# A change to a kernel

A Trainium2 kernel in raw Bass. Each change is traced through the code before it is run; then its result is given, and at the end why.

## The inputs

From the reference program:

~~~python
kernel_name = 'mk_prb_d1_jaxref_r8_7db5b9'
~~~

The reference program's inputs, by name, type and shape:

~~~text
L0_attn_hidden_states: float32 [16, 256, 256]
L0_attn_w_dkv: float32 [128, 256]
L0_attn_w_q: float32 [256, 256]
L0_attn_w_uk: float32 [256, 128]
L0_attn_w_uv: float32 [256, 128]
L0_attn_w_o: float32 [256, 256]
L0_ffn_gate_w: float32 [16, 256]
L0_ffn_expert_gate_up: float32 [16, 352, 256]
L0_ffn_expert_down: float32 [16, 256, 176]
L0_ffn_shared_gate_up: float32 [1408, 256]
L0_ffn_shared_down: float32 [256, 704]
L0_ffn_shared_gate_vec: float32 [1, 256]
~~~

## The kernel

This version passes the check below. Parts that the changes do not touch are left out, as marked.

~~~python
from contextlib import ExitStack
import numpy as np
import concourse.bass as bass
from concourse import mybir
F32 = mybir.dt.float32
F16 = mybir.dt.float16
BF16 = mybir.dt.bfloat16
U32 = mybir.dt.uint32
I32 = mybir.dt.int32
ALU = mybir.AluOpType
ACT = mybir.ActivationFunctionType
AX_X = mybir.AxisListType.X
P = 128
B, S, H = 16, 256, 256
TOK = B * S
HEADS, HD, KV = 16, 16, 128
E, TOPK, I, SI = 16, 4, 176, 704
KC = H // P
GT = 512
NG = TOK // GT
TT = GT // P
BG = GT // S
NF = -(-SI // P)
TILES = TOK // P
SLOT_TILES = (TOK * TOPK + E * (P - 1)) // P
U = 4
SLOT_TILES = -(-SLOT_TILES // U) * U
NR = E + 1
EPS = 1e-5
NEWTON = 4
LN_STEPS = 4 + 3 * NEWTON
GU = 2 * I
EW = KC * GU + 2 * H
FW = 2 * KC * P + H
W_F = E * EW
W_Q = W_F + NF * FW
W_DKV = W_Q + KC * H
W_UKV = W_DKV + KC * KV
W_O = W_UKV + 2 * H
W_R = W_O + KC * H
RPAD = 32
W_ALL = W_R + KC * RPAD
CH = 2 * FW
SMALL = [(W_ALL - CH, CH), (W_Q, W_ALL - CH - W_Q)]
SHARED = [(c, CH) for c in range(W_F, W_Q, CH)]
assert NF % 2 == 0 and EW <= CH and len(SMALL) == 2 and E == 2 * NG
XS, WS = 16.0, 256.0
XW = XS * WS
QS = 4.0
SC = QS * QS * HD ** 0.5
PS = 1024.0
SLOPE = 0.0625
NEG = -(2.0 ** 100)
UNITS = 12
QT = S // P
BANK_S, BANK_T, BANK_O, BANK_X = (0, 1, 2), (3, 4), 5, (6, 7)
LAG_T, LAG_LO, LAG_V = 2, 3, 4
def unit(u):
    if u < 4:
        return 0, [2 * (4 * (u // 2) + j) + u % 2 for j in range(4)], 1
    u -= 4
    return 1, [2 * (2 * (u // 2) + j) + u % 2 for j in range(2)], 2
def lagged(n, s, lag):
    if isinstance(n, int) and (n * UNITS + s - lag < 0 or n * UNITS + s - lag >= B * UNITS):
        return None
    return (s - lag) % UNITS
def build(nc, x, wall, ident, mask, auxq, auxk, iota, tri, tids, jrow, out):
    x_v = x.rearrange("(g t p) h -> g p t h", p=P, t=TT)
    xb_v = x.rearrange("(n t p) h -> n p t h", p=P, t=QT)
    out_v = out.rearrange("(g t p) h -> g p t h", p=P, t=TT)
    xn_d = nc.dram_tensor("xn_d", (TOK, H), F32, kind="Internal").ap()
    xn_v = xn_d.rearrange("(g t p) h -> g p t h", p=P, t=TT)
    base_d = nc.dram_tensor("base_d", (B, P, QT * H), F32, kind="Internal").ap()
    ids_d = nc.dram_tensor("ids_d", (P * SLOT_TILES, 1), I32, kind="Internal").ap()
    y_d = nc.dram_tensor("y_d", (SLOT_TILES * P, H), F32, kind="Internal").ap()
    with ExitStack() as ctx:
        def sb(name, shape, dt=F32):
            return ctx.enter_context(nc.sbuf_tensor(name, shape, dt))
        def sem(name):
            return ctx.enter_context(nc.semaphore(name))
        bank = [ctx.enter_context(nc.psum_tensor(f"bank{i}", [P, 512], F32)) for i in range(8)]
        bank16 = [b[:, :].bitcast(F16) for b in bank]
        whi = sb("whi", [P, W_ALL], F16)
        wlo = sb("wlo", [P, W_ALL], F16)
        xhi = sb("xhi", [P, KC, TOK], F16)
        xlo = sb("xlo", [P, KC, TOK], F16)
        idf = sb("idf", [P, P])
        idh = sb("idh", [P, P], F16)
        idb = sb("idb", [P, P], BF16)
        maskb = sb("maskb", [P, P], BF16)
        trih = sb("trih", [P, P], F16)
        onesh = sb("onesh", [P, P], F16)
# ... lines 93 to 98 left out
        place = sb("place", [P, TILES * TOPK], I32)
        ids = sb("ids", [P, SLOT_TILES], I32)
        idp = sb("idp", [P, 2, TOPK + 1], I32)
        texp = sb("texp", [1, SLOT_TILES], I32)
        arena = sb("arena", [P, 17628])
        def view(at, shape, dt=F32):
            n = int(np.prod(shape))
            n32 = n if dt in (F32, I32, U32) else n // 2
            v = arena[:, at:at + n32]
            if dt != F32:
                v = v.bitcast(dt)
            names = "abcd"[:len(shape)]
            if len(shape) > 1:
                v = v.rearrange(f"p ({' '.join(names)}) -> p {' '.join(names)}", **dict(zip(names[1:], shape[1:])))
            return v, at + n32
        xin, a = view(0, [TT, H])
# ... lines 115 to 117 left out
        stage = [stage0, stage1]
# ... lines 119 to 129 left out
        eq, a = view(a, [TILES, E, TOPK], F16)
        msk, a = view(a, [TILES, E], F16)
        e4, a = view(a, [TILES, TOPK])
        tz, a = view(a, [TILES])
        s4, a = view(a, [TILES])
        r4, a = view(a, [TILES])
        cnt, a = view(a, [E], F16)
        nti, a = view(a, [E], I32)
        nth, a = view(a, [E], I32)
        scan0, a = view(a, [2 * E])
        scan1, a = view(a, [2 * E])
        slf, a = view(a, [TILES, E])
        prod, a = view(a, [TILES, E * TOPK])
        slk, a = view(a, [TILES * TOPK])
        pf, a = view(a, [TILES * TOPK])
        ti, a = view(a, [TILES * TOPK], I32)
        jr, a = view(a, [SLOT_TILES])
        ge, a = view(a, [SLOT_TILES, E])
        te, a = view(a, [SLOT_TILES])
        maskf, a = view(a, [P])
        trif, a = view(a, [P])
        xres, a = view(0, [QT, H])
        base, a = view(a, [QT, H])
        qT, a = view(a, [8, 2 * S], F16)
        kT, a = view(a, [8, 2 * S], F16)
# ... lines 155 to 162 left out
        prob, a = view(a, [3, 4, P])
        pthi, a = view(a, [4, 4 * P], F16)
        ptlo, a = view(a, [4, 4 * P], F16)
        onat, a = view(a, [2, QT, H])
        ohi, a = view(a, [KC, S], F16)
        olo, a = view(a, [KC, S], F16)
        xg, a = view(a, [U, H])
        idc, a = view(a, [U], I32)
        xgh, a = view(a, [2, KC * P], F16)
        xgl, a = view(a, [2, KC * P], F16)
        sg, a = view(a, [2, I])
        hx, a = view(a, [2, 2 * P])
        hth, a = view(a, [2, 2 * P], F16)
        htl, a = view(a, [2, 2 * P], F16)
        yb, a = view(a, [U, H])
        baser, a = view(0, [TT, H])
        yout, a = view(a, [TT, H])
        yg, a = view(a, [TT, TOPK, H])
# ... lines 181 to 186 left out
        const_in = sem("const_in")
        w_in = [sem(f"w_in{i}") for i in range(2)]
        whi_done = sem("whi_done")
        small_done = sem("small_done")
        wlo_done = sem("wlo_done")
        prep = sem("prep")
        zero_done = sem("zero_done")
        x_in = sem("x_in")
# ... lines 195 to 201 left out
        rt_ps = sem("rt_ps")
        lg_done = sem("lg_done")
        rt_step = sem("rt_step")
        top_done = sem("top_done")
        e4_done = sem("e4_done")
        pl_step = sem("pl_step")
        cnt_done = sem("cnt_done")
        pos_ps = sem("pos_ps")
        place_done = sem("place_done")
        copy_done = [sem(f"copy_done{i}") for i in range(2)]
        idc_done = sem("idc_done")
        idy_done = sem("idy_done")
        scat = [sem(f"scat{i}") for i in range(2)]
# ... lines 215 to 273 left out
        def cols(off, n, m):
            return whi[:, off + n * m:off + (n + 1) * m], wlo[:, off + n * m:off + (n + 1) * m]
        def link(eng, sem_, base_, ins, n):
            ins.then_inc(sem_, 1)
            eng.wait_ge(sem_, base_ + n)
        def attention(eng, step, extra, drain):
            def batch(n, half):
                for s in range(UNITS):
                    step(n, s, half, extra)
            for s in range(UNITS):
                extra(-1, s, 1)
            batch(0, 0)
            with eng.Fori(0, (B - 2) // 2) as i:
                batch(2 * i + 1, 1)
                batch(2 * i + 2, 0)
            batch(B - 1, 1)
            for s in range(drain):
                step(B, s, 0, lambda n, s, half: None)
            for s in range(UNITS):
                extra(B, s, 0)
        def expert_rounds(eng, steps):
            last = SLOT_TILES // U
            def take(i, u, k):
                n = i * U + u - k
                r = i if u >= k else i - 1
                if steps[k] is None or (isinstance(i, int) and not 0 <= n < SLOT_TILES):
                    return
                steps[k](*((n, (u - k) % U, r) if k == 3 else (n, (u - k) % U)))
# ... lines 302 to 311 left out
        @block.sync
        def _(sp):
            for s, n in ((xs_done, 16), (wlo_done, 2), (o_used, 1), (bs_done, 16),
                         (tx_ps, U), (xgl_done, 2), (h_done, 2), (htl_done, 2), (y_done[0], 1), (y_done[1], 1),
                         *((s, 16) for s in ys_done), (f_done, 2), (d_used, 4), (tok_done, 4), (out_done, 16)):
                sp.sem_inc(s, n)
            for dst, src in ((idf[:, :], ident), (maskf[:, :], mask), (iot[:, :], iota), (trif[:, :], tri),
                             (aux[:, 0], auxq), (aux[:, 1], auxk), (tid[:, :], tids), (jr[0:1, :], jrow)):
                sp.dma_start(dst, src).then_inc(const_in, 16)
            sp.dma_start(xin, x_v[0]).then_inc(x_in, 16)
            for n, (c, m) in enumerate(SMALL):
                sp.dma_start(stage[n][:, 0:m], wall[:, c:c + m]).then_inc(w_in[n], 16)
            sp.wait_ge(small_done, 2)
            def expert_weights(g):
                for u in range(2):
                    sp.wait_ge(wlo_done, 2 * g + u + 1)
                    sp.dma_start(stage[u][:, 0:EW], wall[:, bass.ds((2 * g + u) * EW, EW)]).then_inc(w_in[u], 16)
            with sp.Fori(0, NG - 1) as g:
                expert_weights(g)
                sp.wait_ge(xn_done, g * TT + TT)
                sp.dma_start(xin, x_v[g + 1]).then_inc(x_in, 16)
                sp.dma_start(xn_v[g], xn).then_inc(xs_done, 16)
            expert_weights(NG - 1)
            sp.wait_ge(xn_done, NG * TT)
            sp.dma_start(xn_v[NG - 1], xn).then_inc(xs_done, 16)
            for n, (c, m) in enumerate(SHARED):
                sp.wait_ge(wlo_done, n + 1 + E)
                sp.dma_start(stage[n % 2][:, 0:m], wall[:, c:c + m]).then_inc(w_in[n % 2], 16)
            sp.wait_ge(zero_done, 1)
            sp.dma_start(ids_d.rearrange("(p j) a -> p (j a)", p=P), ids[:, :]).then_inc(zero_done, 16)
            sp.wait_ge(xs_done, 16 * NG + 16)
            sp.wait_ge(place_done, 2)
            sp.dma_start(xres, xb_v[0]).then_inc(xres_in, 16)
            with sp.Fori(0, B - 1) as n:
                sp.wait_ge(base_done, n + 1)
                sp.dma_start(base_d[n].rearrange("p (t h) -> p t h", t=QT), base).then_inc(bs_done, 16)
                sp.dma_start(xres, xb_v[n + 1]).then_inc(xres_in, 16)
            sp.wait_ge(base_done, B)
            sp.dma_start(base_d[B - 1].rearrange("p (t h) -> p t h", t=QT), base).then_inc(bs_done, 16)
            sp.wait_ge(bs_done, 16 * B + 16)
            base_v = base_d.rearrange("(g b) p h -> g p b h", b=BG)
            baser_v = baser.rearrange("p (b t) h -> p b (t h)", b=BG)
            sp.dma_start(baser_v, base_v[0]).then_inc(base_in, 16)
            with sp.Fori(0, SLOT_TILES // U) as i:
                for u in range(U):
                    sp.wait_ge(y_done[u % 2], i * (U // 2) + u // 2 + 2)
                    sp.dma_start(y_d.rearrange("(j p) h -> j p h", p=P)[i * U + u], yb[:, u]).then_inc(ys_done[u], 16)
            with sp.Fori(0, NG - 1) as g:
                sp.wait_ge(d_used, g * TT + 8)
                sp.dma_start(baser_v, base_v[g + 1]).then_inc(base_in, 16)
                sp.wait_ge(tok_done, g * TT + 8)
                sp.dma_start(out_v[g], yout).then_inc(out_done, 16)
            sp.wait_ge(tok_done, NG * TT + 4)
            sp.dma_start(out_v[NG - 1], yout).then_inc(out_done, 16)
            sp.wait_ge(out_done, 16 * NG + 16)
        @block.gpsimd
        def _(pool):
            nc.gpsimd.memset(ids[:, :], 0).then_inc(zero_done, 1)
            def weights_lo(count, u, c, m):
                pool.wait_ge(whi_done, count)
                nc.gpsimd.tensor_tensor(wlo[:, c], stage[u][:, 0:m], whi[:, c], ALU.subtract).then_inc(wlo_done, 1)
            with pool.Fori(0, NG) as g:
                for u in range(2):
                    weights_lo(2 * g + u + 3, u, bass.ds((2 * g + u) * EW, EW), EW)
            for n, (c, m) in enumerate(SHARED):
                weights_lo(n + 3 + E, n % 2, slice(c, c + m), m)
            pool.wait_ge(place_done, 2)
            pool.wait_ge(zero_done, 17)
            def scatter(i):
                for u in range(2):
                    t = 2 * i + (u - 2)
                    if not isinstance(i, int):
                        pool.wait_ge(scat[u], i * 64 - 64)
                    nc.gpsimd.tensor_copy(idp[:, u, 0:TOPK], place[:, bass.ds(t * TOPK, TOPK)])
                    nc.gpsimd.tensor_copy(idp[:, u, TOPK:TOPK + 1], tid[:, bass.ds(t, 1)]).then_inc(copy_done[u], 1)
                    pool.wait_ge(zero_done, 17)
                    pool.wait_ge(copy_done[u], i)
                    for k in range(TOPK):
                        nc.gpsimd.indirect_dma_start(ids_d, bass.IndirectOffsetOnAxis(idp[:, u, k:k + 1], 0),
                                                     idp[:, u, TOPK:TOPK + 1], None).then_inc(scat[u], 16)
            scatter(1)
            with pool.Fori(2, TILES // 2 + 1) as i:
                scatter(i)
            for i in range(2):
                pool.wait_ge(scat[i], 64 * TILES // 2)
            nc.gpsimd.dma_start(ids[:, :], ids_d.rearrange("(p j) a -> p (j a)", p=P)).then_inc(ids_in, 16)
            pool.wait_ge(ids_in, 16)
            pool.wait_ge(xs_done, 16 * NG + 16)
            with pool.Fori(0, SLOT_TILES // U) as i:
                for u in range(U):
                    pool.wait_ge(tx_ps, i * U + u + 1)
                    nc.gpsimd.tensor_copy(idc[:, u:u + 1], ids[:, bass.ds(i * U + u, 1)]).then_inc(idc_done, 1)
                    pool.wait_ge(zero_done, 17)
                    pool.wait_ge(idc_done, i * U + u + 1)
                    nc.gpsimd.indirect_dma_start(xg[:, u], None, xn_d,
                                                 bass.IndirectOffsetOnAxis(idc[:, u:u + 1], 0)).then_inc(xg_in[u], 16)
            for u in range(U):
                pool.wait_ge(ys_done[u], 16 * SLOT_TILES // U + 16)
            with pool.Fori(0, NG) as g:
                for t in range(TT):
                    pool.wait_ge(tok_done, g * TT + t + 1)
                    nc.gpsimd.tensor_copy(idy[:, t], slot[:, bass.ds((g * TT + t) * TOPK, TOPK)]).then_inc(idy_done, 1)
                    pool.wait_ge(zero_done, 17)
                    pool.wait_ge(idy_done, g * TT + t + 1)
                    for k in range(TOPK):
                        nc.gpsimd.indirect_dma_start(yg[:, t, k], None, y_d,
                                                     bass.IndirectOffsetOnAxis(idy[:, t, k:k + 1], 0)).then_inc(yg_in[t], 16)
        @block.scalar
        def _(act):
            def weights_hi(count, u, c, m):
                act.wait_ge(w_in[u], count)
                nc.scalar.activation(whi[:, c], stage[u][:, 0:m], ACT.Copy, scale=WS)
                nc.scalar.activation(stage[u][:, 0:m], stage[u][:, 0:m], ACT.Copy, scale=WS).then_inc(whi_done, 1)
            for n, (c, m) in enumerate(SMALL):
                act.wait_ge(w_in[n], 16)
# ... lines 427 to 441 left out
            def exps(n, u):
                qt, heads, nk = unit(u)
                act.wait_ge(bias_done, n * UNITS + u + 1)
                sc = bank[BANK_S[u % 3]][:, :].rearrange("p (h k) -> p h k", k=nk * P)
                pr = prob[:, u % 3].rearrange("p b k -> p (b k)").rearrange("p (h k) -> p h k", k=nk * P)
                for j in range(len(heads)):
                    last = nc.scalar.activation(pr[:, j], sc[:, j], ACT.Exp, bias=nbias[:, u % 3, j:j + 1], scale=1.0 / SC)
                last.then_inc(exp_done, 1)
            def extra(n, s, half):
                m = n + 1
                here = not isinstance(n, int) or n < B - 1
                to = 1 - half
                if s == 0 and here:
                    act.wait_ge(c_ps, m + 1)
                    nc.scalar.activation(chi, bank[BANK_X[1]][:, 0:S], ACT.Copy, scale=XS / XW).then_inc(chi_done, 1)
                if s == 1 and here:
                    act.wait_ge(q_ps, m + 1)
                    src = bank[BANK_X[0]][:, :].rearrange("p (h a d) -> p h a d", a=1, d=HD)
                    nc.scalar.activation(qs.rearrange("p t h (a d) -> p (t h) a d", a=4)[:, :, 0:3:2],
                                         src.broadcast_to([P, QT * HEADS, 2, HD]), ACT.Copy,
                                         scale=QS / XW).then_inc(qhi_done, 1)
                if s in (3, 4) and here:
                    t = s - 3
                    x_ = bank[BANK_X[1 - t]]
                    act.wait_ge(kv_ps, m * QT + t + 1)
                    src = x_[:, 0:H].rearrange("p (h a d) -> p h a d", a=1, d=HD)
                    nc.scalar.activation(ks[:, t, :, 0:2 * HD].rearrange("p h (a d) -> p h a d", a=2),
                                         src.broadcast_to([P, HEADS, 2, HD]), ACT.Copy, scale=QS / XW)
                    nc.scalar.activation(vs[:, to * QT + t, :, 0:HD], x_[:, H:2 * H].rearrange("p (h d) -> p h d", d=HD),
                                         ACT.Copy, scale=XS / XW).then_inc(kvhi_done, 1)
                if s in (7, 9) and here:
                    t = (s - 7) // 2
                    act.wait_ge(qT_ps, m * QT + t + 1)
                    nc.scalar.copy(qT[:, :, to * S + t * P:to * S + (t + 1) * P],
                                   bank16[BANK_X[1]].rearrange("p (c q) -> p c q", c=8)).then_inc(qT_done, 1)
                if s == 5 and (not isinstance(n, int) or n > 0):
                    act.wait_ge(oT_ps, n)
                    nc.scalar.activation(ohi.rearrange("p c q -> p (c q)"), bank[BANK_X[1]][:, :],
                                         ACT.Copy).then_inc(ohi_done, 1)
            def step(n, s, half, extra):
                if s:
                    extra(n, s - 1, half)
                if lagged(n, s, LAG_T) is not None:
                    act.wait_ge(pt_ps, n * UNITS + s - LAG_T + 1)
                    nc.scalar.activation(pthi[:, (s - LAG_T) % 4], bank[BANK_T[(s - LAG_T) % 2]][:, :], ACT.Copy,
                                         scale=PS).then_inc(pthi_done, 1)
                if lagged(n, s, 0) is not None:
                    exps(n, s)
            attention(act, step, extra, LAG_T)
            def rows_hi(n, u):
                act.wait_ge(tx_ps, n + 1 + U)
                nc.scalar.activation(xgh[:, u % 2], bank[u % 2][:, 0:2 * P], ACT.Copy, scale=XS).then_inc(xgh_done, 1)
            def silu(n, u):
                act.wait_ge(gu_ps, n + 1)
                nc.scalar.activation(sg[:, u % 2], bank[2 + u % 2][:, 0:I], ACT.Silu, scale=1.0 / XW).then_inc(sg_done, 1)
            def inner_hi(n, u):
                act.wait_ge(th_ps, n + 1)
                nc.scalar.activation(hth[:, u % 2], bank[4 + u % 2][:, 0:2 * P], ACT.Copy).then_inc(hth_done, 1)
            def rows_out(n, u, rounds):
                if u % 2:
                    return
                act.wait_ge(y_ps, n + 1)
                act.wait_ge(ys_done[u], rounds * 16 + 16)
                nc.scalar.activation(yb[:, u], bank[6][:, 0:H], ACT.Copy, scale=1.0 / XW).then_inc(y_done[0], 1)
# ... lines 506 to 511 left out
                      .then_inc(silu_done, 1)
                    act.wait_ge(f_done, g * NF + f + 3)
                    nc.scalar.activation(hhi[:, f % 2], hf[:, f % 2], ACT.Copy).then_inc(fhi_done, 1)
        @block.vector
        def _(dve):
            V = nc.vector
            dve.wait_ge(const_in, 16 * 8)
            V.tensor_copy(idh[:, :], idf[:, :])
            V.tensor_copy(idb[:, :], idf[:, :])
            V.tensor_copy(maskb[:, :], maskf[:, :])
            V.tensor_copy(trih[:, :], trif[:, :])
            V.memset(onesh[:, :], 1.0)
            V.memset(scan0, 0.0)
            V.memset(scan1, 0.0).then_inc(prep, 1)
            V.memset(hx[:, :, I:2 * P], 0.0)
            for n, (c, m) in enumerate(SMALL):
                dve.wait_ge(whi_done, n + 1)
                V.scalar_tensor_tensor(wlo[:, c:c + m], stage[n][:, 0:m], WS, whi[:, c:c + m], ALU.mult, ALU.subtract)\
                 .then_inc(small_done, 1)
            def norm(g):
                dve.wait_ge(x_in, g * 16 + 16)
                for t in range(TT):
                    last = V.bn_stats(stats[:, t], xin[:, t])
                last.then_inc(stat_done, 1)
                dve.wait_ge(stat_done, g + 1)
                V.memset(nwt, 0.0)
                for t in range(TT):
                    last = V.bn_aggr(mv[:, t], stats[:, t])
                last.then_inc(ln_stat, 1)
                dve.wait_ge(ln_stat, g * LN_STEPS + 1)
                n = 1
                def step(ins):
                    nonlocal n
                    n += 1
                    link(dve, ln_stat, g * LN_STEPS, ins, n)
                step(V.tensor_scalar(var, mv[:, :, 1], EPS, None, ALU.add))
                step(V.tensor_scalar(rstd.bitcast(I32), var.bitcast(I32), 1, None, ALU.logical_shift_right))
                step(V.tensor_scalar(rstd.bitcast(I32), rstd.bitcast(I32), -1.0, float(0x5F3759DF), ALU.mult, ALU.add))
                for _ in range(NEWTON):
                    step(V.scalar_tensor_tensor(nwt, rstd, -0.5, rstd, ALU.mult, ALU.mult))
                    step(V.tensor_tensor(nwt, nwt, var, ALU.mult))
                    step(V.scalar_tensor_tensor(rstd, nwt, 1.5, rstd, ALU.add, ALU.mult))
                assert n == LN_STEPS
                dve.wait_ge(xs_done, g * 16 + 16)
                for t in range(TT):
                    V.tensor_scalar(xn[:, t], xin[:, t], mv[:, t, 0:1], rstd[:, t:t + 1],
                                    ALU.subtract, ALU.mult).then_inc(xn_done, 1)
            STEPS = 4
            def top(g):
                dve.wait_ge(rt_ps, g + 1)
                n = 0
                def step(ins):
                    nonlocal n
                    n += 1
                    link(dve, rt_step, g * STEPS, ins, n)
                V.tensor_copy(lg[:, :, 0:NR], bank[2][:, 0:TT * RPAD].rearrange("p (t e) -> p t e", t=TT)[:, :, 0:NR])\
                 .then_inc(lg_done, 1)
                dve.wait_ge(prep, 1)
                dve.wait_ge(lg_done, g + 1)
                for t in range(TT):
# ... lines 572 to 585 left out
                with nc.allow_low_precision("zeros and ones"):
                    V.tensor_reduce(msk[:, bass.ds(g * TT, TT)], eq[:, bass.ds(g * TT, TT)], AX_X, ALU.add)\
                     .then_inc(top_done, 1)
                assert n == STEPS
            def rows_turned_lo(g):
                for c in range(KC):
                    dve.wait_ge(xhi_done, g * KC + c + 1)
                    V.scalar_tensor_tensor(xlo[:, c, bass.ds(g * GT, GT)], bank[c][:, :], XS, xhi[:, c, bass.ds(g * GT, GT)],
                                           ALU.mult, ALU.subtract).then_inc(xlo_done, 1)
            norm(0)
            with dve.Fori(0, NG - 1) as g:
                rows_turned_lo(g)
                norm(g + 1)
                top(g)
            rows_turned_lo(NG - 1)
            top(NG - 1)
            done = 0
            def step(ins):
                nonlocal done
                done += 1
                link(dve, pl_step, 0, ins, done)
            dve.wait_ge(top_done, NG)
            with nc.allow_low_precision("counts up to 32"):
                V.tensor_reduce(cnt, msk.rearrange("p t e -> p e t"), AX_X, ALU.add).then_inc(cnt_done, 1)
            dve.wait_ge(e4_done, 1)
            step(V.tensor_reduce(s4, e4, AX_X, ALU.add))
            step(V.reciprocal(r4, s4))
            V.tensor_tensor(cw4[:, :, :], e4, r4.rearrange("p (t a) -> p t a", a=1).broadcast_to([P, TILES, TOPK]), ALU.mult)
            V.tensor_scalar(sgate[:, :], tz, 1.0, 0.5 / XW, ALU.add, ALU.mult)
            dve.wait_ge(pos_ps, 2)
            step(V.tensor_scalar(nti, bank[1][:, 0:E], float(P - 1), None, ALU.add))
            step(V.tensor_scalar(nth, nti, P.bit_length() - 1, None, ALU.logical_shift_right))
            a_, b_ = scan0, scan1
            step(V.tensor_copy(a_[:, E:2 * E], nth))
            for d in (1, 2, 4, 8):
                step(V.tensor_tensor(b_[:, E:2 * E], a_[:, E:2 * E], a_[:, E - d:2 * E - d], ALU.add))
                a_, b_ = b_, a_
            first = a_[:, E - 1:2 * E - 1]
            step(V.scalar_tensor_tensor(slf, first.rearrange("p (a e) -> p a e", a=1).broadcast_to([P, TILES, E]), float(P),
                                        bank[0][:, :].rearrange("p (t e) -> p t e", e=E), ALU.mult, ALU.add))
            step(V.tensor_tensor(prod.rearrange("p t (e k) -> p t e k", k=TOPK).rearrange("p t e k -> p (t e) k"),
                                 eq.rearrange("p t e k -> p (t e) k"),
                                 slf.rearrange("p t (e a) -> p (t e) a", a=1).broadcast_to([P, TILES * E, TOPK]), ALU.mult))
            step(V.tensor_reduce(slk.rearrange("p (t k) -> p t k", k=TOPK),
                                 prod.rearrange("p t (e k) -> p t k e", k=TOPK), AX_X, ALU.add))
            step(V.tensor_copy(slot[:, :], slk))
            step(V.tensor_scalar(ti, slot[:, :], P - 1, None, ALU.bitwise_and))
            step(V.tensor_copy(pf, ti))
            step(V.tensor_scalar(ti, slot[:, :], P.bit_length() - 1, None, ALU.logical_shift_right))
            step(V.tensor_copy(slk, ti))
            step(V.scalar_tensor_tensor(place[:, :], pf, float(SLOT_TILES), slk, ALU.mult, ALU.add))
            step(V.tensor_tensor(ge[0:1], jr[0:1, :].rearrange("p (j a) -> p j a", a=1).broadcast_to([1, SLOT_TILES, E]),
                                 first[0:1].rearrange("p (a e) -> p a e", a=1).broadcast_to([1, SLOT_TILES, E]), ALU.is_ge))
            step(V.tensor_reduce(te[0:1], ge[0:1], AX_X, ALU.add))
            V.tensor_scalar(texp[:, :], te[0:1], float(EW), float(-EW), ALU.mult, ALU.add).then_inc(place_done, 1)
            dve.wait_ge(place_done, 1)
            dve.wait_ge(xs_done, 16 * NG + 16)
            dve.wait_ge(wlo_done, 2 + E + len(SHARED))
            V.memset(vs[:, :, :, HD:HD + 1], 1.0)
            V.memset(qs[:, :, :, 48:64], 0.0)
            V.memset(ks[:, :, :, 48:64], 0.0).then_inc(place_done, 1)
            dve.wait_ge(place_done, 2)
            for t in range(QT):
                for n, buf in enumerate((qs, ks)):
                    last = V.tensor_copy(buf[:, t, :, 48:50], aux[:, n, t:t + 1, 0:2].broadcast_to([P, HEADS, 2]))
            last.then_inc(aux_done, 1)
            def tile_out(n, qt, half):
                dve.wait_ge(pv_ps, n * UNITS + (12 if qt else 4))
                o = bank[BANK_O][:, :].rearrange("p (h c) -> p h c", h=HEADS)
                V.reciprocal(rrec[:, qt].rearrange("p (h a) -> p h a", a=1), o[:, :, HD:HD + 1]).then_inc(rrec_done, 1)
                dve.wait_ge(rrec_done, n * QT + qt + 1)
                V.tensor_tensor(onat[:, half, qt].rearrange("p (h d) -> p h d", d=HD), o[:, :, 0:HD],
                                rrec[:, qt].rearrange("p (h a) -> p h a", a=1).broadcast_to([P, HEADS, HD]),
                                ALU.mult).then_inc(o_used, 1)
            def row_max(n, u):
                qt, heads, nk = unit(u)
                dve.wait_ge(s_ps, n * UNITS + u + 1)
                V.tensor_reduce(nmax[:, u % 3, 0:len(heads)],
                                bank[BANK_S[u % 3]][:, :].rearrange("p (h k) -> p h k", k=nk * P),
                                AX_X, ALU.max, negate=True).then_inc(max_done, 1)
            def bias(n, u):
                heads = unit(u)[1]
                dve.wait_ge(max_done, n * UNITS + u + 1)
                V.tensor_scalar(nbias[:, u % 3, 0:len(heads)], nmax[:, u % 3, 0:len(heads)], 1.0 / SC, None,
                                ALU.mult).then_inc(bias_done, 1)
            def extra(n, s, half):
                m = n + 1
                here = not isinstance(n, int) or n < B - 1
                before = not isinstance(n, int) or n > 0
                to = 1 - half
                if s == 0 and here:
                    dve.wait_ge(chi_done, m + 1)
                    V.scalar_tensor_tensor(clo, bank[BANK_X[1]][:, 0:S], XS / XW, chi, ALU.mult, ALU.subtract)\
                     .then_inc(clo_done, 1)
                if s == 1 and here:
                    dve.wait_ge(qhi_done, m + 1)
                    qv = qs.rearrange("p t h d -> p (t h) d")
                    V.scalar_tensor_tensor(qv[:, :, HD:2 * HD], bank[BANK_X[0]][:, :].rearrange("p (h d) -> p h d", d=HD),
                                           QS / XW, qv[:, :, 0:HD], ALU.mult, ALU.subtract).then_inc(qlo_done, 1)
                if s in (3, 4) and here:
                    t = s - 3
                    x_ = bank[BANK_X[1 - t]]
                    dve.wait_ge(kvhi_done, m * QT + t + 1)
                    V.scalar_tensor_tensor(ks[:, t, :, 2 * HD:3 * HD], x_[:, 0:H].rearrange("p (h d) -> p h d", d=HD),
                                           QS / XW, ks[:, t, :, 0:HD], ALU.mult, ALU.subtract)
                    v = vs[:, to * QT + t]
                    V.scalar_tensor_tensor(v[:, :, HD + 2:2 * HD + 2], x_[:, H:2 * H].rearrange("p (h d) -> p h d", d=HD),
                                           XS / XW, v[:, :, 0:HD], ALU.mult, ALU.subtract).then_inc(kvlo_done, 1)
                if s in (6, 10) and here:
                    t = (s - 6) // 4
                    dve.wait_ge(kT_ps, m * QT + t + 1)
                    V.tensor_copy(kT[:, :, to * S + t * P:to * S + (t + 1) * P],
                                  bank16[BANK_X[0]].rearrange("p (c q) -> p c q", c=8)).then_inc(kT_done, 1)
                if s == 5 and before:
                    dve.wait_ge(ohi_done, n)
                    V.scalar_tensor_tensor(olo.rearrange("p c q -> p (c q)"), bank[BANK_X[1]][:, :], 1.0,
                                           ohi.rearrange("p c q -> p (c q)"), ALU.mult, ALU.subtract).then_inc(olo_done, 1)
                if s == 8 and before:
                    dve.wait_ge(xres_in, n * 16)
                    dve.wait_ge(bs_done, n * 16)
                    dve.wait_ge(wo_ps, n)
                    V.scalar_tensor_tensor(base.rearrange("p t h -> p (t h)"), bank[BANK_X[0]][:, :], 1.0 / XW,
                                           xres.rearrange("p t h -> p (t h)"), ALU.mult, ALU.add).then_inc(base_done, 1)
            def step(n, s, half, extra):
                if lagged(n, s, 0) is not None:
                    row_max(n, s)
                if s in (7, 11):
                    extra(n, s - 1, half)
                if lagged(n, s, 0) is not None:
                    bias(n, s)
                if lagged(n, s, LAG_LO) is not None:
                    dve.wait_ge(pthi_done, n * UNITS + s - LAG_LO + 1)
                    V.scalar_tensor_tensor(ptlo[:, (s - LAG_LO) % 4], bank[BANK_T[(s - LAG_LO) % 2]][:, :], PS,
                                           pthi[:, (s - LAG_LO) % 4], ALU.mult, ALU.subtract).then_inc(ptlo_done, 1)
                v = lagged(n, s, LAG_V)
                if v == 3:
                    tile_out(n, 0, half)
                if v == 11:
                    tile_out(n - 1, 1, 1 - half)
                if s and s not in (7, 11):
                    extra(n, s - 1, half)
            attention(dve, step, extra, LAG_V)
            def rows_lo(n, u):
                dve.wait_ge(xgh_done, n + 1)
                V.scalar_tensor_tensor(xgl[:, u % 2], bank[u % 2][:, 0:2 * P], XS, xgh[:, u % 2], ALU.mult,
                                       ALU.subtract).then_inc(xgl_done, 1)
            def inner(n, u):
                dve.wait_ge(sg_done, n + 1)
                V.scalar_tensor_tensor(hx[:, u % 2, 0:I], bank[2 + u % 2][:, I:2 * I], XS / XW, sg[:, u % 2],
                                       ALU.mult, ALU.mult).then_inc(h_done, 1)
            def inner_lo(n, u):
                dve.wait_ge(hth_done, n + 1)
                V.scalar_tensor_tensor(htl[:, u % 2], bank[4 + u % 2][:, 0:2 * P], 1.0, hth[:, u % 2], ALU.mult,
                                       ALU.subtract).then_inc(htl_done, 1)
            def rows_out(n, u, rounds):
                if u % 2 == 0:
                    return
                dve.wait_ge(y_ps, n + 1)
                dve.wait_ge(ys_done[u], rounds * 16 + 16)
                V.tensor_scalar(yb[:, u], bank[7][:, 0:H], 1.0 / XW, None, ALU.mult).then_inc(y_done[1], 1)
            expert_rounds(dve, (rows_lo, inner, inner_lo, rows_out))
            def shared_inner(g, f):
                dve.wait_ge(silu_done, g * NF + f + 1)
                dve.wait_ge(u_ps, g * NF + f + 1)
                V.scalar_tensor_tensor(hf[:, f % 2], bank[2 * (f % 2) + 1][:, :], XS / XW, sgs[:, f % 2],
                                       ALU.mult, ALU.mult).then_inc(f_done, 1)
                dve.wait_ge(fhi_done, g * NF + f + 1)
                V.tensor_tensor(hlo[:, f % 2], hf[:, f % 2], hhi[:, f % 2], ALU.subtract).then_inc(flo_done, 1)
            def shared_out(g):
                dve.wait_ge(base_in, g * 16 + 16)
                dve.wait_ge(d_ps, g * NF + NF)
                for t in range(TT):
                    V.scalar_tensor_tensor(acc[:, t, 0], bank[4 + t // 2][:, (t % 2) * H:(t % 2 + 1) * H],
                                           sgate[:, bass.ds(g * TT + t, 1)], baser[:, t], ALU.mult,
                                           ALU.add).then_inc(d_used, 1)
# ... lines 761 to 785 left out
        def _(pe):
            mm = nc.tensor.matmul
            def three(dst, pairs, start=True, stop=True, **more):
                n = 0
                for (lh, ll), (rh, rl) in pairs:
                    for a, b in ((lh, rh), (lh, rl), (ll, rh)):
                        last = mm(dst, a, b, start=start and n == 0, stop=stop and n == 3 * len(pairs) - 1, **more)
                        n += 1
                return last
            pe.wait_ge(prep, 1)
            pe.wait_ge(small_done, 2)
            with pe.Fori(0, NG) as g:
                pe.wait_ge(xn_done, g * TT + TT)
# ... lines 799 to 803 left out
                pe.wait_ge(xlo_done, g * KC + KC)
                for t in range(TT):
                    ts = bass.ds(g * GT + t * P, P)
                    last = three(bank[2][:, t * RPAD:t * RPAD + NR],
                                 [((xhi[:, k, ts], xlo[:, k, ts]), [w[:, 0:NR] for w in cols(W_R, k, RPAD)]) for k in range(KC)])
                last.then_inc(rt_ps, 1)
            pe.wait_ge(top_done, NG)
            mskf = msk.rearrange("p t e -> p (t e)")
            for d in range(1, TILES):
                mm(bank[0][:, d * E:], onesh[:, :], mskf[:, 0:(TILES - d) * E], start=d == 1, stop=False,
                   skip_group_check=True)
            last = mm(bank[0][:, :], trih[:, :], mskf, start=False, stop=True, skip_group_check=True)
            last.then_inc(pos_ps, 1)
            pe.wait_ge(cnt_done, 1)
            mm(bank[1][:, 0:E], onesh[:, :], cnt, start=True, stop=True).then_inc(pos_ps, 1)
            pe.wait_ge(aux_done, 1)
            def scores(n, u, half):
                qt, heads, nk = unit(u)
                dst = bank[BANK_S[u % 3]][:, :].rearrange("p (h k) -> p h k", k=nk * P)
                if u == 0:
                    pe.wait_ge(qT_done, n * QT + QT)
                    pe.wait_ge(kT_done, n * QT + QT)
                if not isinstance(n, int) or n * UNITS + u >= 3:
                    pe.wait_ge(exp_done, n * UNITS + u - 2)
                b0 = half * S
                for j, h in enumerate(heads):
                    r = 64 * (h % 2)
                    last = mm(dst[:, j], qT[r:r + 64, h // 2, b0 + qt * P:b0 + (qt + 1) * P],
                              kT[r:r + 64, h // 2, b0:b0 + nk * P],
                              start=j == 0, stop=False, skip_group_check=True)
                last = mm(dst[:, :, (nk - 1) * P:nk * P], idb[:, :],
                          maskb[:, :].rearrange("p (a k) -> p a k", a=1).broadcast_to([P, len(heads), P]),
                          start=False, stop=True, skip_group_check=True)
                last.then_inc(s_ps, 1)
            def transpose_probs(n, s):
                m = s - LAG_T
                pe.wait_ge(exp_done, n * UNITS + m + 1)
                if not isinstance(n, int) or n * UNITS + m >= 2:
                    pe.wait_ge(ptlo_done, n * UNITS + m - 1)
                for i in range(4):
                    last = nc.tensor.transpose(bank[BANK_T[m % 2]][:, i * P:(i + 1) * P], prob[:, m % 3, i], idf[:, :])
                last.then_inc(pt_ps, 1)
# ... lines 846 to 921 left out
            def step(n, s, half, extra):
                if lagged(n, s, 0) is not None:
                    scores(n, s, half)
                if lagged(n, s, LAG_T) is not None:
                    transpose_probs(n, s)
                v = lagged(n, s, LAG_V)
                if v is not None:
                    values(n, s, v, half if s >= LAG_V else 1 - half)
                extra(n, s, half)
            attention(pe, step, extra, LAG_V)
            pe.wait_ge(wlo_done, 2 + E + len(SHARED))
            pe.wait_ge(base_done, B)
            offs = [pe.alloc_register(f"expert_columns{u}") for u in range(U)]
            def expert(n, u):
                pe.reg_load(offs[u], texp[0:1, bass.ds(n, 1)])
            def columns_of(u):
                return pe.snap(offs[u], min_val=0, max_val=(E - 1) * EW)
            def rows(n, u, rounds):
                pe.wait_ge(xg_in[u], rounds * 16 + 16)
                pe.wait_ge(xgl_done, n + 1)
                for c in range(KC):
                    last = nc.tensor.transpose(bank[u % 2][:, c * P:(c + 1) * P], xg[:, u, c * P:(c + 1) * P], idf[:, :])
                last.then_inc(tx_ps, 1)
            def gate_up(n, u):
                off = columns_of(u)
                pe.wait_ge(xgl_done, n + 3)
                pe.wait_ge(h_done, n + 1)
                three(bank[2 + u % 2][:, 0:GU],
                      [((xgh[:, u % 2, c * P:(c + 1) * P], xgl[:, u % 2, c * P:(c + 1) * P]),
                        [w[:, bass.ds(off + c * GU, GU)] for w in (whi, wlo)]) for c in range(KC)]).then_inc(gu_ps, 1)
            def turn(n, u):
                pe.wait_ge(h_done, n + 3)
                pe.wait_ge(htl_done, n + 1)
                for c in range(2):
                    last = nc.tensor.transpose(bank[4 + u % 2][:, c * P:(c + 1) * P], hx[:, u % 2, c * P:(c + 1) * P], idf[:, :])
                last.then_inc(th_ps, 1)
            def down(n, u, rounds):
                off = columns_of(u)
                pe.wait_ge(htl_done, n + 3)
                pe.wait_ge(y_done[u % 2], rounds * 2 + u // 2 + 1)
                three(bank[6 + u % 2][:, 0:H],
                      [((hth[:, u % 2, c * P:(c + 1) * P], htl[:, u % 2, c * P:(c + 1) * P]),
                        [w[:, bass.ds(off + KC * GU + c * H, H)] for w in (whi, wlo)]) for c in range(2)]).then_inc(y_ps, 1)
            last_round = SLOT_TILES // U
            def take(i, u):
                for k, stepk in enumerate((rows, gate_up, turn, down)):
                    n = i * U + u - k
                    if k == 2 and not (isinstance(i, int) and i * U + u >= SLOT_TILES):
                        expert(i * U + u, u)
                    if isinstance(i, int) and not 0 <= n < SLOT_TILES:
                        continue
                    r = i if u >= k else i - 1
                    if k in (0, 3):
                        stepk(n, (u - k) % U, r)
                    else:
                        stepk(n, (u - k) % U)
# ... lines 978 to 1020 left out
    def chunked(w, n):
        return w.T.reshape(-1, P, n).transpose(1, 0, 2).reshape(P, -1)
# ... lines 1023 to 1030 left out
def constants():
# ... lines 1032 to 1039 left out
    iota = np.tile(np.arange(E, dtype=f32), (P, 1))
# ... lines 1041 to 1044 left out
def kernel(**inputs):
# ... lines 1046 to 1057 left out
    args = [nc.dram_tensor(f"in_{n}", v.shape, mybir.dt.from_np(v.dtype), kind="ExternalInput").ap()
            for n, v in arrays.items()]
    out = nc.dram_tensor("out", (TOK, H), F32, kind="ExternalOutput").ap()
# ... lines 1061 to 1064 left out
~~~

## The check

Each version is built for the chip and then run in the instruction-level simulator with its race detector on. The run must end, and the outputs must be finite and agree with the reference within bounds. A version can fail by a data race, a semaphore race, a deadlock, NaN or inf, wrong values, a read of memory that it has not written, or a refusal by the build. The simulator fills memory that was never written with NaN and refuses most reads of bytes that still belong to an earlier tile. The race detector takes semaphore waits and drains, with what follows from them, as order. Queue order serves between TensorE's matmuls and transposes, except in the row-tile case below; on another engine it does not order a compute instruction's write after an earlier compute instruction's read, whatever the distance. It also counts as data races, when nothing orders them, two engines on one PSUM bank and 32-partition quadrant, reads included; two matmuls from different row tiles of one tiling mode into one bank and quadrant; and two Pool instructions in which different Q7 cores both read or both write the same 16 partitions, the cores being counted from each operand's start partition. A wait on an engine's compute instruction covers its earlier compute instructions. Most reads of SBUF or PSUM bytes last written under another tensor's name are refused, padding included.

## Change 1, to the kernel above

~~~diff
--- before.py
+++ after.py
@@ -23,6 +23,7 @@
 NF = -(-SI // P)
 TILES = TOK // P
 SLOT_TILES = (TOK * TOPK + E * (P - 1)) // P
+PRE = 1
 U = 4
 SLOT_TILES = -(-SLOT_TILES // U) * U
 NR = E + 1
@@ -133,7 +134,7 @@
         tz, a = view(a, [TILES])
         s4, a = view(a, [TILES])
         r4, a = view(a, [TILES])
-        cnt, a = view(a, [E], F16)
+        pre, a = view(a, [2, (TILES + 1) * E], F16)
         nti, a = view(a, [E], I32)
         nth, a = view(a, [E], I32)
         scan0, a = view(a, [2 * E])
@@ -143,9 +144,6 @@
         slk, a = view(a, [TILES * TOPK])
         pf, a = view(a, [TILES * TOPK])
         ti, a = view(a, [TILES * TOPK], I32)
-        jr, a = view(a, [SLOT_TILES])
-        ge, a = view(a, [SLOT_TILES, E])
-        te, a = view(a, [SLOT_TILES])
         maskf, a = view(a, [P])
         trif, a = view(a, [P])
         xres, a = view(0, [QT, H])
@@ -166,12 +164,15 @@
         onat, a = view(a, [2, QT, H])
         ohi, a = view(a, [KC, S], F16)
         olo, a = view(a, [KC, S], F16)
+        hx, a = view(a, [2, 2 * P])
+        firsts, b = view(a, [E])
+        jr, b = view(b, [SLOT_TILES])
+        ge, b = view(b, [SLOT_TILES, E])
         xg, a = view(a, [U, H])
         idc, a = view(a, [U], I32)
         xgh, a = view(a, [2, KC * P], F16)
         xgl, a = view(a, [2, KC * P], F16)
         sg, a = view(a, [2, I])
-        hx, a = view(a, [2, 2 * P])
         hth, a = view(a, [2, 2 * P], F16)
         htl, a = view(a, [2, 2 * P], F16)
         yb, a = view(a, [U, H])
@@ -205,7 +206,8 @@
         top_done = sem("top_done")
         e4_done = sem("e4_done")
         pl_step = sem("pl_step")
-        cnt_done = sem("cnt_done")
+        pre_done = sem("pre_done")
+        te_step = sem("te_step")
         pos_ps = sem("pos_ps")
         place_done = sem("place_done")
         copy_done = [sem(f"copy_done{i}") for i in range(2)]
@@ -315,10 +317,10 @@
                          (tx_ps, U), (xgl_done, 2), (h_done, 2), (htl_done, 2), (y_done[0], 1), (y_done[1], 1),
                          *((s, 16) for s in ys_done), (f_done, 2), (d_used, 4), (tok_done, 4), (out_done, 16)):
                 sp.sem_inc(s, n)
+            sp.dma_start(xin, x_v[0]).then_inc(x_in, 16)
             for dst, src in ((idf[:, :], ident), (maskf[:, :], mask), (iot[:, :], iota), (trif[:, :], tri),
                              (aux[:, 0], auxq), (aux[:, 1], auxk), (tid[:, :], tids), (jr[0:1, :], jrow)):
                 sp.dma_start(dst, src).then_inc(const_in, 16)
-            sp.dma_start(xin, x_v[0]).then_inc(x_in, 16)
             for n, (c, m) in enumerate(SMALL):
                 sp.dma_start(stage[n][:, 0:m], wall[:, c:c + m]).then_inc(w_in[n], 16)
             sp.wait_ge(small_done, 2)
@@ -392,6 +394,14 @@
             scatter(1)
             with pool.Fori(2, TILES // 2 + 1) as i:
                 scatter(i)
+            width = E
+            while width > 1:
+                width //= 2
+                pool.wait_ge(te_step, E.bit_length() - width.bit_length())
+                nc.gpsimd.tensor_tensor(ge[0:1, :, 0:width], ge[0:1, :, 0:width], ge[0:1, :, width:2 * width],
+                                        ALU.add).then_inc(te_step, 1)
+            pool.wait_ge(te_step, E.bit_length())
+            nc.gpsimd.tensor_scalar(texp[:, :], ge[0:1, :, 0], float(EW), float(-EW), ALU.mult, ALU.add).then_inc(te_step, 1)
             for i in range(2):
                 pool.wait_ge(scat[i], 64 * TILES // 2)
             nc.gpsimd.dma_start(ids[:, :], ids_d.rearrange("(p j) a -> p (j a)", p=P)).then_inc(ids_in, 16)
@@ -515,19 +525,6 @@
         @block.vector
         def _(dve):
             V = nc.vector
-            dve.wait_ge(const_in, 16 * 8)
-            V.tensor_copy(idh[:, :], idf[:, :])
-            V.tensor_copy(idb[:, :], idf[:, :])
-            V.tensor_copy(maskb[:, :], maskf[:, :])
-            V.tensor_copy(trih[:, :], trif[:, :])
-            V.memset(onesh[:, :], 1.0)
-            V.memset(scan0, 0.0)
-            V.memset(scan1, 0.0).then_inc(prep, 1)
-            V.memset(hx[:, :, I:2 * P], 0.0)
-            for n, (c, m) in enumerate(SMALL):
-                dve.wait_ge(whi_done, n + 1)
-                V.scalar_tensor_tensor(wlo[:, c:c + m], stage[n][:, 0:m], WS, whi[:, c:c + m], ALU.mult, ALU.subtract)\
-                 .then_inc(small_done, 1)
             def norm(g):
                 dve.wait_ge(x_in, g * 16 + 16)
                 for t in range(TT):
@@ -593,6 +590,20 @@
                     V.scalar_tensor_tensor(xlo[:, c, bass.ds(g * GT, GT)], bank[c][:, :], XS, xhi[:, c, bass.ds(g * GT, GT)],
                                            ALU.mult, ALU.subtract).then_inc(xlo_done, 1)
             norm(0)
+            dve.wait_ge(const_in, 16 * 8)
+            V.tensor_copy(idh[:, :], idf[:, :])
+            V.tensor_copy(idb[:, :], idf[:, :])
+            V.tensor_copy(maskb[:, :], maskf[:, :])
+            V.tensor_copy(trih[:, :], trif[:, :])
+            V.memset(onesh[:, :], 1.0)
+            V.memset(scan0, 0.0)
+            V.memset(pre, 0.0)
+            V.memset(scan1, 0.0).then_inc(prep, 1)
+            V.memset(hx[:, :, I:2 * P], 0.0)
+            for n, (c, m) in enumerate(SMALL):
+                dve.wait_ge(whi_done, n + 1)
+                V.scalar_tensor_tensor(wlo[:, c:c + m], stage[n][:, 0:m], WS, whi[:, c:c + m], ALU.mult, ALU.subtract)\
+                 .then_inc(small_done, 1)
             with dve.Fori(0, NG - 1) as g:
                 rows_turned_lo(g)
                 norm(g + 1)
@@ -605,14 +616,25 @@
                 done += 1
                 link(dve, pl_step, 0, ins, done)
             dve.wait_ge(top_done, NG)
+            mskf = msk.rearrange("p t e -> p (t e)")
+            src = 0
             with nc.allow_low_precision("counts up to 32"):
-                V.tensor_reduce(cnt, msk.rearrange("p t e -> p e t"), AX_X, ALU.add).then_inc(cnt_done, 1)
+                step(V.tensor_copy(pre[:, 0, E:], mskf))
+                for d in (1, 2, 4, 8, 16):
+                    n = d * E
+                    V.tensor_copy(pre[:, 1 - src, 0:n + E], pre[:, src, 0:n + E])
+                    ins = V.tensor_tensor(pre[:, 1 - src, n + E:], pre[:, src, n + E:], pre[:, src, E:-n], ALU.add)
+                    src = 1 - src
+                    if d < TILES // 2:
+                        step(ins)
+                ins.then_inc(pre_done, 1)
+            assert src == PRE
             dve.wait_ge(e4_done, 1)
             step(V.tensor_reduce(s4, e4, AX_X, ALU.add))
             step(V.reciprocal(r4, s4))
             V.tensor_tensor(cw4[:, :, :], e4, r4.rearrange("p (t a) -> p t a", a=1).broadcast_to([P, TILES, TOPK]), ALU.mult)
             V.tensor_scalar(sgate[:, :], tz, 1.0, 0.5 / XW, ALU.add, ALU.mult)
-            dve.wait_ge(pos_ps, 2)
+            dve.wait_ge(pos_ps, 1)
             step(V.tensor_scalar(nti, bank[1][:, 0:E], float(P - 1), None, ALU.add))
             step(V.tensor_scalar(nth, nti, P.bit_length() - 1, None, ALU.logical_shift_right))
             a_, b_ = scan0, scan1
@@ -621,6 +643,7 @@
                 step(V.tensor_tensor(b_[:, E:2 * E], a_[:, E:2 * E], a_[:, E - d:2 * E - d], ALU.add))
                 a_, b_ = b_, a_
             first = a_[:, E - 1:2 * E - 1]
+            V.tensor_copy(firsts[0:1], first[0:1])
             step(V.scalar_tensor_tensor(slf, first.rearrange("p (a e) -> p a e", a=1).broadcast_to([P, TILES, E]), float(P),
                                         bank[0][:, :].rearrange("p (t e) -> p t e", e=E), ALU.mult, ALU.add))
             step(V.tensor_tensor(prod.rearrange("p t (e k) -> p t e k", k=TOPK).rearrange("p t e k -> p (t e) k"),
@@ -633,11 +656,7 @@
             step(V.tensor_copy(pf, ti))
             step(V.tensor_scalar(ti, slot[:, :], P.bit_length() - 1, None, ALU.logical_shift_right))
             step(V.tensor_copy(slk, ti))
-            step(V.scalar_tensor_tensor(place[:, :], pf, float(SLOT_TILES), slk, ALU.mult, ALU.add))
-            step(V.tensor_tensor(ge[0:1], jr[0:1, :].rearrange("p (j a) -> p j a", a=1).broadcast_to([1, SLOT_TILES, E]),
-                                 first[0:1].rearrange("p (a e) -> p a e", a=1).broadcast_to([1, SLOT_TILES, E]), ALU.is_ge))
-            step(V.tensor_reduce(te[0:1], ge[0:1], AX_X, ALU.add))
-            V.tensor_scalar(texp[:, :], te[0:1], float(EW), float(-EW), ALU.mult, ALU.add).then_inc(place_done, 1)
+            V.scalar_tensor_tensor(place[:, :], pf, float(SLOT_TILES), slk, ALU.mult, ALU.add).then_inc(place_done, 1)
             dve.wait_ge(place_done, 1)
             dve.wait_ge(xs_done, 16 * NG + 16)
             dve.wait_ge(wlo_done, 2 + E + len(SHARED))
@@ -724,6 +743,9 @@
                     tile_out(n - 1, 1, 1 - half)
                 if s and s not in (7, 11):
                     extra(n, s - 1, half)
+            V.tensor_tensor(ge[0:1], jr[0:1, :].rearrange("p (j a) -> p j a", a=1).broadcast_to([1, SLOT_TILES, E]),
+                            firsts[0:1].rearrange("p (a e) -> p a e", a=1).broadcast_to([1, SLOT_TILES, E]),
+                            ALU.is_ge).then_inc(te_step, 1)
             attention(dve, step, extra, LAG_V)
             def rows_lo(n, u):
                 dve.wait_ge(xgh_done, n + 1)
@@ -807,15 +829,10 @@
                     last = three(bank[2][:, t * RPAD:t * RPAD + NR],
                                  [((xhi[:, k, ts], xlo[:, k, ts]), [w[:, 0:NR] for w in cols(W_R, k, RPAD)]) for k in range(KC)])
                 last.then_inc(rt_ps, 1)
-            pe.wait_ge(top_done, NG)
-            mskf = msk.rearrange("p t e -> p (t e)")
-            for d in range(1, TILES):
-                mm(bank[0][:, d * E:], onesh[:, :], mskf[:, 0:(TILES - d) * E], start=d == 1, stop=False,
-                   skip_group_check=True)
-            last = mm(bank[0][:, :], trih[:, :], mskf, start=False, stop=True, skip_group_check=True)
-            last.then_inc(pos_ps, 1)
-            pe.wait_ge(cnt_done, 1)
-            mm(bank[1][:, 0:E], onesh[:, :], cnt, start=True, stop=True).then_inc(pos_ps, 1)
+            pe.wait_ge(pre_done, 1)
+            mm(bank[0][:, :], onesh[:, :], pre[:, PRE, 0:TILES * E], start=True, stop=False)
+            mm(bank[0][:, :], trih[:, :], msk.rearrange("p t e -> p (t e)"), start=False, stop=True)
+            mm(bank[1][:, 0:E], onesh[:, :], pre[:, PRE, TILES * E:], start=True, stop=True).then_inc(pos_ps, 1)
             pe.wait_ge(aux_done, 1)
             def scores(n, u, half):
                 qt, heads, nk = unit(u)
@@ -931,6 +948,7 @@
             attention(pe, step, extra, LAG_V)
             pe.wait_ge(wlo_done, 2 + E + len(SHARED))
             pe.wait_ge(base_done, B)
+            pe.wait_ge(te_step, E.bit_length() + 1)
             offs = [pe.alloc_register(f"expert_columns{u}") for u in range(U)]
             def expert(n, u):
                 pe.reg_load(offs[u], texp[0:1, bass.ds(n, 1)])
~~~

### Trace

**Step 1. Hunks.**
1. Adds `PRE = 1`.
2. `cnt` is replaced by `pre`, F16 `[2, 33*16]`.
3. `jr`, `ge` and `te` leave the routing region.
4. `hx` moves before `xg`. `firsts`, `jr` and `ge` are placed through `b` on the bytes of `xg` onward.
5. `cnt_done` is replaced by `pre_done` and `te_step`.
6. SP: the first `xin` load moves ahead of the constants.
7. Pool: adds a halving sum over `ge`, then `texp`, counted on `te_step`.
8. DVE: the setup block moves behind `norm(0)` and gains `memset(pre)`.
9. DVE: adds a prefix scan in `pre`, and `pos_ps` is awaited at 1.
10. DVE: copies into `firsts`.
11. DVE: `place` now raises `place_done`.
12. DVE: `ge` is computed just before `attention`.
13. PE: three matmuls into banks 0 and 1, one `pos_ps` increment.
14. PE: waits for `te_step` at 6.

Constants: TILES = 32, E = 16, SLOT_TILES = (16384+2032)//128 = 143, rounded to 144.

**Step 2. Does the moved setup block close a cycle?**
`norm(0)` waits on `x_in` ≥ 16 (the first DMA), on `xs_done` ≥ 16 (preset by SP) and on its own counters. None of these needs `prep` or `small_done`. The setup then waits on `const_in` ≥ 128, still eight DMAs, and on `whi_done`, which ACT raises after the SMALL loads. SP issues those before `wait_ge(small_done, 2)`. PE waits on `prep` and `small_done` before `xn_done`. No cycle forms.

**Step 3. Arena layout.**
The first region grows by 528−8 words and loses 144+2304+144, so it shrinks.

In the second region `a` ends where it did, since `hx` only changes order. The `b` views take 16+144+2304 = 2464 words. `xg` through `yb` take 1024+4+256+256+352+256+256+1024 = 3428 words, so `b` fits inside them.

Is `hx`, or `jr` (loaded at the start), overwritten by a first-region view? `hx` now sits 1892 words lower. The first region's sizes are in lines left out (115–129, 155–162), so the offsets cannot be formed. The printed first region is 2072 words shorter, which is more than the shift.

**Step 4. Values of the scan.**
Slot 0 of `pre[:,0]` is zero from the memset. Slots 1..32 receive `mskf`, 512 elements into `E:`. For each d, with n = 16d, slots 0..d are copied, and slot j > d becomes src[j] + src[j−d].
- d=1: the output `32:528` has 496 elements, and `E:-n` is `16:512`, also 496.
- d=16: `272:528` and `16:272` both have 256 elements.

The result is an inclusive scan shifted by one slot, so slot t holds the count of tiles below t and slot 32 holds the total. `src` runs 0→1→0→1→0→1, which equals PRE. Counts up to 32 are exact in fp16. `mm(onesh, pre[PRE, 0:512])` sums over partitions and gives what the old 31 matmuls gave. `pre[PRE, 512:]` equals the old `cnt`.

**Step 5. Ordering inside the scan.**
Each round's copy carries no increment, but the add behind it does, and a wait on an instruction covers earlier ones.
- d=1 writes `pre[1]` after the memset. `top` waits on `prep`, which `memset(scan1)` raises after `memset(pre)`, so this is ordered.
- d=2 writes `pre[0]`, which d=1 read. `step(ins)` waited on d=1.
- d=4 and d=8 follow in the same way.
- d=16 has `16 < 16` false, so there is no `step`, and `ins` gets only `then_inc(pre_done, 1)`. Its reader is PE, behind `pe.wait_ge(pre_done, 1)`.

Within one round the copy and the add write disjoint ranges.

**Step 6. The removed `pe.wait_ge(top_done, NG)` and the PSUM banks.**
DVE waits on `top_done` ≥ 8 before the scan, so `pre_done` implies it. That covers `msk` and the last DVE reads of banks 0 and 1 in `rows_turned_lo(7)`, which waited on `xhi_done` from ACT. Bank 0 has a whole-bank `start=True` matmul and then one accumulating matmul.

`pos_ps` now reaches only 1, on the bank 1 matmul. The Trainium skill, "PSUM — Partial Sum Buffer", states that matmuls complete in program order, so DVE's read of bank 0 for `slf` is covered. No printed line still waits for `pos_ps` at 2.

**Step 7. `firsts`, `ge` and `place_done`.**
The `firsts` copy reads `first` behind the last scan `step`. The following `step` on `slf` covers its write. The `ge` instruction reads `firsts` much later, and it reads `jr` behind `const_in`. `place_done` still goes 1 (on `place`) and then 2 (on the `ks` memset). `first` and `jr` both start at partition 0.

**Step 8. Counts on `te_step`.**
`E.bit_length()` is 5, and DVE makes the count 1.

| width | wait | count after |
|---|---|---|
| 8 | 5−4 = 1 | 2 |
| 4 | 5−3 = 2 | 3 |
| 2 | 5−2 = 3 | 4 |
| 1 | 5−1 = 4 | 5 |

`texp` waits for 5 and makes 6, and PE waits for 6. Each value has one possible producer. DVE reaches `ge` without needing Pool's later work, because `wlo_done` precedes the scatters. The sum in `ge[0,:,0]` equals the old `te`. All operands are in SBUF, which is legal for Pool. The fp32-to-I32 output holds integers up to 15×1216 = 18240.

**Step 9. Reuse of the `ge` bytes by `xg`, `idc`, `xgh`, `xgl`, `sg`, `hth`, `htl` and `yb`.**
The first overwrite is Pool's copy into `idc`, at word 1024 of that region, which lies inside `ge` (160..2464). `texp` reads `ge[0,j,0]` at words 160+16j, and j = 54 gives exactly 1024. So `idc[0,0]` overwrites a word that `texp` reads.

Does anything order the two? Between them stand `wait_ge(scat)`, the `ids` DMA, `wait_ge(ids_in, 16)`, `wait_ge(xs_done)` and `wait_ge(tx_ps, 1)`.
- `tx_ps` is preset to 4, so trip i=0 (waits 1..4) passes without PE.
- Pool never waits for `te_step` ≥ 6.
- `scat` comes from DMAs issued before `texp`.
- `ids_in` comes from a DMA issued after `texp` on the same queue, without a wait on it. Its completion shows that the DMA finished, not that `texp` completed.

The check says queue order off TensorE does not order a compute instruction's write after an earlier compute instruction's read, whatever the distance. The wait on `ids_in` would cover `texp` only if a DMA's completion counted as a Pool instruction's completion. The Trainium skill, "GPSIMD Engine Reference", says a Pool instruction's completion does not hold back the next one. On the printed lines the pair is unordered.

The `xg` gathers wait on `idc_done`, which covers `texp` as an earlier Pool instruction. ACT and DVE writes follow PE, which waited for 6. Only the u=0 `idc` copy is exposed.

**Step 10. Q7 core rule.**
The new instructions use partition 0, counted from start partition 0, so core 0. The neighbouring copies also start at partition 0, so no two cores share partitions.

**Step 11. Weighing.**
The scan, the semaphore counts and the PSUM order all close. One access stays open: the write of `idc[:, 0:1]` after `texp`'s read of `ge[0,54,0]`, with no wait on `te_step` ≥ 6 on Pool. The overlap follows from printed sizes and is the same on every schedule. The version escapes only if the detector lets `ids_in` cover earlier Pool instructions. An arena overlap of `jr` or `hx` in omitted lines is a lesser possibility. The forecast is a data race.

Verdict before the run: it fails with a data race (chance of passing: 36 in 100).

### Result

The version failed with a data race.

~~~text
RaceCondition: Single-core race (core 0)
WRITE(arena) without proper synchronization with prior op READ(arena) which is Pool instruction #230, but this WRITE is only synchronized with Pool instructions through #228.
Prior Instruction I-392 :  PL TensorScalarPtr wait:S[te_step]>=5 out=[dt.int32@texp_set:[[144, 1], [1, 144]]] in=[dt.float32@arena_set+14360:[[17628, 1], [16, 144]], 1216, -1216] op0=AluOpType.mult reverse0=False op1=AluOpType.add reverse1=False apply_transpose=False is_tensor_scalar_addr=False is_scalar_tensor_tensor=False is_tensor_tensor_scan=False negate_second_output=False  update:S[te_step]++1
Current Instruction I-408 :  PL TensorCopy out=[dt.int32@arena_set+15224:[[17628, 128], [1, 1]]] in=[dt.int32@ids_set:R[Pool_tmp_411][[144, 128], [1, 1]]]  update:S[idc_done]++1
~~~

## Trying a fix

Step 9 found this fault: Pool instruction #230, I-392, is the `texp` read at `arena_set+14360`; I-408 writes `idc[:, 0:1]` at 15224, and (15224-14360)/16 = 54. Pool needs a wait for `te_step` 6 before the gather loop, which covers every `idc` write.

~~~diff
--- before.py
+++ after.py
@@ -407,4 +407,5 @@
             nc.gpsimd.dma_start(ids[:, :], ids_d.rearrange("(p j) a -> p (j a)", p=P)).then_inc(ids_in, 16)
             pool.wait_ge(ids_in, 16)
+            pool.wait_ge(te_step, E.bit_length() + 1)
             pool.wait_ge(xs_done, 16 * NG + 16)
             with pool.Fori(0, SLOT_TILES // U) as i:
~~~

The wait returns only after `texp` has made count 6, so its read precedes every `idc` write and the gathers into `xg`. `texp` is already issued by then and needs nothing behind the wait, so no cycle or new count arises. Later writes over `ge` follow PE, which waits for 6. Left over is a second fault hidden behind this stop, in the expert rounds, such as an overlap resting on left-out lines; the printed lines show none. Chance of passing: 91 in 100.

The patched version passed the check.

The run confirms that the pair is now ordered and that no further fault shows in this check; the patched version was not run on a chip. The patch cures the fault the check reported. It gives up only the possible overlap of `texp` with the work behind `ids_in`; the `ids` load may still overlap it. The same wait directly behind the `texp` instruction would also order the pair, holding back that load's issue too.

## Why change 1 failed

The deciding rule is the check's: off TensorE, queue order does not order a compute instruction's write after an earlier compute instruction's read, whatever the distance. The waits between the two instructions count DMAs or a preset semaphore, not the reader's completion. In the original kernel `ge` lay in the routing region and Pool never read it.

On a chip, likely only the checker objects (not run). The shared word is in partition 0, served by core 0 in both instructions. The Trainium skill, "GPSIMD Engine Reference", says a core starts the next instruction after finishing its share of the previous one, so the check is stricter than the page here.

The trace in hindsight. Step 9 decided it, with the right pair, the right word and the missing wait. Step 3 has one slip: left-out lines 155–162 stand behind `kT`, in the second region, so only lines 115–129 hide sizes of the first.

The message settles the doubt in steps 9 and 11: the wait on `ids_in` does not cover `texp`. Step 9's citation concerns different cores, so it does not show harm on a chip.

Step 3 could not place `jr` and `hx` against the first region, whose sizes are left out. Step 2 relied on left-out ACT lines for `whi_done`. The patched version keeps that layout and order, so in the simulator neither is a fault.

To carry over. When a new view is laid over the bytes of later buffers, compute which words the later writes hit. Then check that each such write is ordered after the last read by a compute instruction, by a wait on the reader's increment or on that of a later compute instruction of its engine, by a drain, or by what follows from these. Off TensorE this holds even when reader and writer share an engine; waits on DMAs or preset semaphores that do not depend on the reader do not serve.
